# A change to a kernel

A Trainium2 kernel in raw Bass. Each change is traced through the code before it is run; then its result is given, and at the end why.

## The inputs

From the reference program:

~~~python
kernel_name = 'mk_gnn_resnorm_d1_gnn_r8_35aaa1'
_drawn_inputs = setup_inputs
def setup_inputs(seed: int=0):
    np.random.seed(seed)
    _w = jnp.asarray
    def _rec_inputs():
        import jax
        import jax.numpy as jnp
        _gk = jax.random.key(seed)
        x = -0.0005121 + 1.001 * jax.random.normal(jax.random.fold_in(_gk, 1), (6250, 64), jnp.float32)
        src = jax.random.randint(jax.random.fold_in(_gk, 2), (200000,), 0, 6250, jnp.int32)
        dst = jax.random.randint(jax.random.fold_in(_gk, 3), (200000,), 0, 6250, jnp.int32)
        _o = jnp.argsort(dst, stable=True)
        src = src[_o]
        dst = dst[_o]
        edge_attr_64 = -9.77346e-05 + 0.999888 * jax.random.normal(jax.random.fold_in(_gk, 12), (200000, 64), jnp.float32)
        return (x, src, dst, edge_attr_64)
    x, src, dst, edge_attr_64 = _rec_inputs()
    def _L0_gnn_setup():
        import jax, jax.numpy as jnp
        import numpy as np
        N_NODES = 6250
        N_EDGES = 100000
        D_EDGE = 64
        D_NODE = 64
        D_IN = 2 * D_EDGE + D_NODE
        D_HID = 256
        D_OUT = 64
        key = jax.random.key(seed)
        ks = jax.random.split(key, 6)
        node_feat = jax.random.normal(ks[0], (N_NODES, D_NODE), dtype=jnp.float32)
        edge_feat = jax.random.normal(ks[1], (N_EDGES, D_EDGE), dtype=jnp.float32)
        senders = jax.random.randint(ks[2], (N_EDGES,), 0, N_NODES, dtype=jnp.int32)
        receivers = jax.random.randint(ks[3], (N_EDGES,), 0, N_NODES, dtype=jnp.int32)
        W1 = jax.random.normal(ks[4], (D_IN, D_HID), dtype=jnp.float32) * (1.0 / np.sqrt(D_IN))
        b1 = jnp.zeros((D_HID,), dtype=jnp.float32)
        W2 = jax.random.normal(ks[5], (D_HID, D_OUT), dtype=jnp.float32) * (1.0 / np.sqrt(D_HID))
        b2 = jnp.zeros((D_OUT,), dtype=jnp.float32)
        return {'node_feat': node_feat, 'edge_feat': edge_feat, 'senders': senders, 'receivers': receivers, 'W1': W1, 'b1': b1, 'W2': W2, 'b2': b2}
    _L0_gnn_all = _L0_gnn_setup()
    _L0_gnn_in = {k: v for k, v in _L0_gnn_all.items() if k in ('W1', 'b1', 'W2', 'b2')}
    del _L0_gnn_all
    return {'x': x, 'src': src, 'dst': dst, 'edge_attr_64': edge_attr_64, 'L0_gnn_W1': _L0_gnn_in['W1'], 'L0_gnn_b1': _L0_gnn_in['b1'], 'L0_gnn_W2': _L0_gnn_in['W2'], 'L0_gnn_b2': _L0_gnn_in['b2']}
def setup_inputs(seed=0):
    import zlib
    import numpy as np
    out = dict(_drawn_inputs(seed))
    spreads = {'L0_gnn_b1': (0.0, 0.355), 'L0_gnn_b2': (0.0, 0.281)}
    factors = {}
    for name, (base, spread) in spreads.items():
        noise = np.random.default_rng([zlib.crc32(name.encode()), seed]).standard_normal(out[name].shape)
        drawn = base * np.exp(spread * noise) if base else spread * noise
        out[name] = jnp.asarray(drawn.astype(out[name].dtype))
    for name, factor in factors.items():
        out[name] = (out[name] * factor).astype(out[name].dtype)
    return out
~~~

## The kernel

This version passes the check below. Parts that the changes do not touch are left out, as marked.

~~~python
from contextlib import ExitStack
import concourse.bass as bass
from concourse import mybir
from concourse.alu_op_type import AluOpType as ALU
N_NODES = 6250
N_EDGES = 200000
D = 64
D_HID = 256
P = 128
EPS = 1e-05
COLS = 16
QUAD = 4
QUADS = COLS // QUAD
CHUNK = P * COLS
N_CHUNKS = -(-N_EDGES // CHUNK)
LAST_EDGES = N_EDGES - (N_CHUNKS - 1) * CHUNK
LAST_PARTS = LAST_EDGES // COLS
PAD = CHUNK - LAST_EDGES
PAIRS = N_CHUNKS // 2
assert N_CHUNKS % 2 == 0 and LAST_EDGES % COLS == 0 and PAD <= LAST_EDGES
OUT_TABLES = 4
TABLE_ROWS = 6400
SPARE = N_NODES
ZERO_TIMES = 5
assert TABLE_ROWS >= N_NODES + P and TABLE_ROWS % P == 0
NT = N_NODES // P
N_TILES = NT + 1
REST = N_NODES - NT * P
GT = 4
assert NT % (2 * GT) == 0
SHARE = 5
SHARE_FROM = COLS - SHARE
GROUP_BLOCKS = 7
GROUP_NODES = GROUP_BLOCKS * P
NODE_GROUPS = -(-N_NODES // GROUP_NODES)
UNITS = 6
SHARE_CHUNKS = N_CHUNKS - 2 - NODE_GROUPS * UNITS
SHARE_PAIRS = SHARE_CHUNKS // 2
UNIT_TILES = SHARE_CHUNKS // UNITS
SLOT_W = 3 * D + 2
OH_BUFS = 3
assert SHARE_CHUNKS % 2 == 0 and SHARE_CHUNKS % UNITS == 0 and UNIT_TILES % OH_BUFS == 0
assert NODE_GROUPS * GROUP_NODES <= TABLE_ROWS
ALL_TABLES = OUT_TABLES + 1
POW = 60
def build(nc, x, src, dst, edges, w1, b1, w2, b2, consts, out):
# ... lines 47 to 49 left out
    ACT = mybir.ActivationFunctionType
    AX = mybir.AxisListType
    fp16 = mybir.dt.float16
    out_tab = nc.dram_tensor("out_tables", (ALL_TABLES * TABLE_ROWS, D), fp32, kind="Internal").ap()
    slot_tab = nc.dram_tensor("slot_tiles", (NODE_GROUPS, P, SHARE_CHUNKS * SLOT_W), bf16, kind="Internal").ap()
    in_tab = nc.dram_tensor("in_table", (TABLE_ROWS, D), fp32, kind="Internal").ap()
    with ExitStack() as ctx:
        def sb(name, shape, dt=fp32):
            return ctx.enter_context(nc.sbuf_tensor(name, shape, dt))
        def ps(name, shape):
            return ctx.enter_context(nc.psum_tensor(name, shape, fp32))
        def sem(name):
            return ctx.enter_context(nc.semaphore(name))
# ... lines 63 to 110 left out
        with ExitStack() as early:
            def sb_early(name, shape, dt=fp32):
                return early.enter_context(nc.sbuf_tensor(name, shape, dt))
# ... lines 114 to 121 left out
            node_hi_i = sb_early("node_hi_i", [P, SHARE_CHUNKS, SHARE], i32)
        with ExitStack() as middle:
            def sb_middle(name, shape, dt=fp32):
                return middle.enter_context(nc.sbuf_tensor(name, shape, dt))
            to_slot = [sb_middle(f"to_slot{b}", [P, SHARE, GROUP_NODES], bf16) for b in range(2)]
            slots_out = [sb_middle(f"slots_out{b}", [P, NODE_GROUPS, SLOT_W], bf16) for b in range(2)]
            slots_in = [sb_middle(f"slots_in{b}", [P, UNIT_TILES, SLOT_W], bf16) for b in range(2)]
            to_node = [sb_middle(f"to_node{k}", [P, GROUP_NODES], bf16) for k in range(OH_BUFS)]
            slot_rel = [sb_middle(f"slot_rel{b}", [P, UNIT_TILES]) for b in range(2)]
            group_sum = sb_middle("group_sum", [P, GROUP_BLOCKS, D])
        with ExitStack() as late:
            def sb_late(name, shape, dt=fp32):
                return late.enter_context(nc.sbuf_tensor(name, shape, dt))
            tabs = [sb_late(f"tabs{b}", [P, ALL_TABLES, GT * D]) for b in range(2)]
            xT = [sb_late(f"xT{b}", [D, GT * P]) for b in range(2)]
            y = sb_late("y", [P, GT, D])
            y_sum = sb_late("y_sum", [P, GT, D])
            hid = sb_late("hid", [P, 2, GT * P])
        room = sb("room", [P, 12200])
        w1io = sb("w1io", [P, D_HID])
        w1x = sb("w1x", [D, D_HID])
        w2s = sb("w2s", [P, 2, 2 * D])
        b1s = sb("b1s", [P, 2])
        b2s = sb("b2s", [P, D])
        xs = sb("xs", [P, N_TILES, D])
        bank = [ps(f"bank{n}", [P, 512]) for n in range(8)]
        ps_nodes = bank[0]
        ps_pay = bank[1]
        ps_win = bank[2]
        ps_winT = bank[3][0:D, 0:P]
        ps_share = bank[4:8]
        s_cst = sem("s_cst")
        s_row = [sem(f"s_row{n}") for n in range(2)]
        s_w = sem("s_w")
        s_x = sem("s_x")
        s_xz = sem("s_xz")
        s_one = sem("s_one")
        s_zero = sem("s_zero")
        s_pad = sem("s_pad")
        s_pre = sem("s_pre")
        s_tp = sem("s_tp")
        s_te = sem("s_te")
        s_b = sem("s_b")
        s_f = [sem(f"s_f{n}") for n in range(2)]
        s_lo_rows = sem("s_lo_rows")
        s_hi_rows = sem("s_hi_rows")
        s_feat = [sem(f"s_feat{b}") for b in range(2)]
        s_hi = sem("s_hi")
        s_rest = sem("s_rest")
        s_mid = sem("s_mid")
        s_lo = sem("s_lo")
        s_nodes = sem("s_nodes")
        s_same = sem("s_same")
        s_hot = sem("s_hot")
        s_rel = sem("s_rel")
        s_pay = sem("s_pay")
        s_quad = sem("s_quad")
        s_ev = sem("s_ev")
        s_wsum = sem("s_wsum")
        s_wT = sem("s_wT")
        s_wadd = sem("s_wadd")
        s_rep = sem("s_rep")
        s_tgt = sem("s_tgt")
        s_free = sem("s_free")
        s_tab = [sem(f"s_tab{k}") for k in range(OUT_TABLES)]
        s_in = sem("s_in")
        s_inl = sem("s_inl")
        s_in_ready = sem("s_in_ready")
        s_inT = sem("s_inT")
        s_ranks = sem("s_ranks")
        s_nodes_in = sem("s_nodes_in")
        s_to_slot = sem("s_to_slot")
        s_slot = sem("s_slot")
        s_slot_ev = sem("s_slot_ev")
        s_slot_out = [sem(f"s_slot_out{b}") for b in range(2)]
        s_slot_in = [sem(f"s_slot_in{b}") for b in range(2)]
        s_slot_rel = sem("s_slot_rel")
        s_to_node = sem("s_to_node")
        s_tile = sem("s_tile")
        s_sums = sem("s_sums")
        s_flush = sem("s_flush")
        s_share_out = sem("s_share_out")
        s_tail = sem("s_tail")
        s_ina = sem("s_ina")
        s_agg = sem("s_agg")
        GROUPS = NT // GT
        x_out = [sb(f"x_out{b}", [P, GT, 2 * D]) for b in range(2)]
        stats = sb("stats", [P, GT, 6])
        mv = sb("mv", [P, GT, 2])
        var_eps = sb("var_eps", [P, GT])
        minus_half = sb("minus_half", [P, GT])
        in_now = sb("in_now", [P, D])
        rstd = sb("rstd", [P, GT])
        s_load = [sem(f"s_load{b}") for b in range(2)]
        s_sum = sem("s_sum")
        s_xg = sem("s_xg")
        s_nt = sem("s_nt")
        s_cat = sem("s_cat")
        s_h = sem("s_h")
        s_relu = sem("s_relu")
        s_o = sem("s_o")
        s_y = sem("s_y")
        s_yb = sem("s_yb")
        s_st = sem("s_st")
        s_ag = sem("s_ag")
        s_mv = sem("s_mv")
        s_rs = sem("s_rs")
        s_ln = sem("s_ln")
        s_out = sem("s_out")
        PRE_FLAG = 24
        W_LOADS = 5
        block = ctx.enter_context(nc.Block())
        class Mode:
            def __init__(self, n, cols=COLS, window=False, share=False, sums=False, only=0):
                self.n, self.cols, self.window, self.share, self.sums, self.only = n, cols, window, share, sums, only
                self.quads = [(QUAD * q, min(QUAD, cols - QUAD * q)) for q in range(-(-cols // QUAD))]
        SHARING = Mode(0, SHARE_FROM, window=True, share=True)
        SUMMING = Mode(0, window=True, sums=True)
        PLAIN = Mode(0, window=True)
        BY_DST = Mode(1)
        SHARE_BY_SRC = Mode(0, only=SHARE_FROM)
        SHARE_QUADS = len(SHARING.quads)
        assert SHARE_QUADS % 2 == 1
        def quad_no(c, mode):
            return SHARE_QUADS * c if mode is SHARING else QUADS * c - (QUADS - SHARE_QUADS) * SHARE_CHUNKS
        def quad_buf(q, b, mode):
            return (b + q) % 2 if mode is SHARING else q % 2
        def main_loop(e, pair, before_group=None, after_group=None):
            with e.Fori(0, SHARE_PAIRS) as i:
                pair(i, SHARING, None)
            with e.Fori(0, NODE_GROUPS) as g:
                if before_group:
                    before_group(g)
                with e.Fori(0, UNITS // 2) as k:
                    pair(g * (UNITS // 2) + k + SHARE_PAIRS, SUMMING, (g, k))
                if after_group:
                    after_group(g)
            pair(PAIRS - 1, PLAIN, None)
        row_view = [v[0:(N_CHUNKS - 1) * CHUNK].rearrange("(c k) -> c k", k=CHUNK) for v in (src, dst)]
        ROUNDS = -(-NODE_GROUPS // 2)
        PRE_RANKS = 19
        def unit_tiles(q):
            return range(UNIT_TILES * q // QUADS, UNIT_TILES * (q + 1) // QUADS)
        TB = 5
        TBATCH = [(n, a, min(a + TB, COLS)) for n in range(2) for a in range(0, COLS, TB)]
        BATCHES = len(TBATCH) // 2
        def tiles_of(t, g, lead=0):
            if isinstance(g, int) and g == GROUPS:
                return t[lead + NT * P:lead + (NT + 1) * P, :]
            return t[bass.ds(g * (GT * P) + lead, GT * P), :].rearrange("(p t) d -> p (t d)", t=GT)
        def tiles_in(g):
            return 1 if isinstance(g, int) and g == GROUPS else GT
        def tile_cols(t, g, n):
            return t[:, bass.ds(g * GT, n), :]
        def all_groups(e, group):
            with e.Fori(0, GROUPS // 2 - 1) as j:
                for b in range(2):
                    group(j, 2 * j + b, b)
            for g in range(GROUPS - 2, GROUPS + 1):
                group(g // 2, g, g % 2)
        @block.sync
        def _(e):
# ... lines 284 to 291 left out
            def load_chunks(pair, first_chunk, last_pair):
                for b in range(2):
                    c = first_chunk + b
                    e.wait_ge(s_rest, c + 1)
                    if last_pair and b == 1:
                        e.wait_ge(s_pad, 1 if first_chunk == N_CHUNKS - 2 else 2)
                        e.dma_start(feat[b][0:LAST_PARTS, :, :],
                                    edges[(N_CHUNKS - 1) * CHUNK:N_EDGES, :].rearrange(
                                        "(p j) d -> p j d", j=COLS)).then_inc(s_feat[b], 16)
                    else:
                        at = (2 * pair + b) * CHUNK
                        e.dma_start(feat[b][:, :, :],
                                    edges[bass.ds(at, CHUNK), :].rearrange(
                                        "(p j) d -> p j d", j=COLS)).then_inc(s_feat[b], 16)
            def load_pair(i, mode, at):
                if mode is not SUMMING:
                    load_chunks(i, 2 * i, mode is PLAIN)
                    return
                g, k = at
# ... lines 311 to 313 left out
                for b in range(2):
                    u = UNITS * g + 2 * k + b
                    e.wait_ge(s_tile, UNIT_TILES * (u + 1) + 1)
                    e.dma_start(slots_in[b][:, :, :].rearrange("p t w -> p (t w)"),
# ... lines 318 to 321 left out
            with e.Fori(0, NODE_GROUPS) as g:
                with e.Fori(0, UNITS // 2) as k:
                    load_pair(g * (UNITS // 2) + k + SHARE_PAIRS, SUMMING, (g, k))
            load_pair(PAIRS - 1, PLAIN, None)
            e.wait_ge(s_pre, PRE_FLAG)
            again = e.value_load(flag_i[0:1, 0:1], min_val=0, max_val=1)
            with e.If(again > 0):
                with e.Fori(PAIRS, 2 * PAIRS - 1) as i:
                    load_chunks(i - PAIRS, 2 * i, False)
                load_chunks(PAIRS - 1, 2 * (2 * PAIRS - 1), True)
                with e.Fori(2 * PAIRS, 2 * PAIRS + SHARE_PAIRS) as i:
                    load_chunks(i - 2 * PAIRS, 2 * i, False)
# ... lines 334 to 336 left out
            def load_group(g, b):
                n = tiles_in(g)
                for k in range(ALL_TABLES):
                    e.dma_start(tabs[b][:, k, 0:n * D], tiles_of(out_tab, g, k * TABLE_ROWS)).then_inc(s_load[b], 16)
            def group(j, g, b):
                if not isinstance(g, int) or g + 2 <= GROUPS:
                    e.wait_ge(s_sum, g + 1)
                    load_group(g + 2, b)
                e.wait_ge(s_ln, g + 1)
                if isinstance(g, int) and g == GROUPS:
                    e.dma_start(out[NT * P:N_NODES, :], xs[0:REST, NT, :]).then_inc(s_out, 16)
                else:
                    e.dma_start(tiles_of(out, g), tile_cols(xs, g, GT).rearrange("p r d -> p (r d)")).then_inc(s_out, 16)
            e.wait_ge(s_agg, 1)
# ... lines 351 to 357 left out
        def _(e):
# ... lines 359 to 362 left out
            def clear(table, s):
                e.dma_start(table.rearrange("(p t r) d -> p t (r d)", p=P, t=ZERO_TIMES),
                            zeros[:, :, :].to_broadcast([P, ZERO_TIMES, zeros.shape[2]])).then_inc(s, 16)
# ... lines 366 to 368 left out
            def uses(k, cols):
                return len(range(k, cols, OUT_TABLES))
            def add_chunk(c, b, mode):
                e.wait_ge(s_tgt, c + 1)
                for t in range(mode.cols):
                    if t % QUAD == 0:
                        e.wait_ge(s_ev, quad_no(c, mode) + t // QUAD + 3)
                    at = bass.IndirectOffsetOnAxis(ap=target[b][:, t:t + 1], axis=0)
                    if mode.window:
                        k, turn = t % OUT_TABLES, t // OUT_TABLES + 1
                        if mode is SHARING:
                            before_it = uses(k, SHARE_FROM) * c + turn
                        else:
                            before_it = uses(k, COLS) * c + (
                                turn - (uses(k, COLS) - uses(k, SHARE_FROM)) * SHARE_CHUNKS)
                        e.wait_ge(s_tab[k], 16 * before_it)
                        e.nop(nofuse=True)
                        e.indirect_dma_start(out_tab, at, payload[b][:, t, :], None,
                                             element_offset=k * TABLE_ROWS * D, compute_op=ALU.add).then_inc(s_tab[k], 16)
                    else:
                        e.wait_ge(s_in, 16 * (COLS * (c - N_CHUNKS) + t + 1))
                        e.nop(nofuse=True)
                        e.indirect_dma_start(in_tab if mode is BY_DST else out_tab, at, payload[b][:, t, :], None,
                                             compute_op=ALU.add).then_inc(s_in, 16)
                    if t == QUAD - 1:
                        e.sem_inc(s_free, 1)
            def add_pair(i, mode, at):
                for b in range(2):
                    add_chunk(2 * i + b, b, mode)
# ... lines 398 to 411 left out
            def group(j, g, b):
                e.wait_ge(s_ag, g + 1)
                e.nop(nofuse=True)
                e.tensor_tensor(rstd[:, 0:tiles_in(g)], var_eps[:, 0:tiles_in(g)], minus_half[:, 0:tiles_in(g)],
                                ALU.pow).then_inc(s_rs, 1)
            all_groups(e, group)
        @block.scalar
        def _(e):
# ... lines 420 to 443 left out
            def split_hi(i, c, b):
                e.wait_ge(s_feat[b], 16 * (i + 1))
                e.wait_ge(s_quad, QUADS * c + 1)
                e.activation(parts[b][:, :, 1:1 + D], feat[b][:, :, :], ACT.Copy).then_inc(s_hi, 1)
            def split_mid(c, b):
                e.wait_ge(s_rest, c + 3)
                e.activation(parts[b][:, :, 1 + D:1 + 2 * D], rest[b][:, :, :], ACT.Copy).then_inc(s_mid, 1)
            def chunk(i, c, b, mode, ahead):
                if ahead:
                    split_hi(i + b, c + 1, 1 - b)
                if mode.share:
                    e.activation(parts[b][:, SHARE_FROM:COLS, 1 + 3 * D:1 + SLOT_W],
                                 share_nodes[:, bass.ds(c, 1), :, :].rearrange("p a k w -> p (a k) w"),
                                 ACT.Copy).then_inc(s_nodes_in, 1)
                e.wait_ge(s_free, c + 1)
                for q, (t, n) in enumerate(mode.quads):
                    e.wait_ge(s_pay, quad_no(c, mode) + q + 1)
                    quad = ps_pay[:, 0:n * (D + 1)].rearrange("p (t d) -> p t d", d=D + 1)
                    e.activation(payload[b][:, t:t + n, :], quad[:, :, 1:D + 1], ACT.Copy)
                    e.activation(weights[b][:, t:t + n], quad[:, :, 0], ACT.Copy).then_inc(s_ev, 1)
                    if ahead and q == 0:
                        split_mid(c + 1, 1 - b)
                if mode.share:
                    e.wait_ge(s_slot_out[b], 16 * (i + 1))
                    for r in range(ROUNDS):
                        e.wait_ge(s_slot, ROUNDS * c + r + 1)
                        n = min(2, NODE_GROUPS - 2 * r)
                        e.activation(slots_out[b][:, 2 * r:2 * r + n, :],
                                     ps_share[r % 2][:, 0:n * SLOT_W].rearrange("p (g w) -> p g w", w=SLOT_W),
                                     ACT.Copy).then_inc(s_slot_ev, 1)
                    e.wait_ge(s_slot_ev, ROUNDS * c + ROUNDS + 2)
                    e.dma_start(slot_tab[:, :, bass.ds(c * SLOT_W, SLOT_W)].rearrange("g p w -> p g w"),
                                slots_out[b][:, :, :]).then_inc(s_slot_out[b], 16)
            def chunk_pair(i, mode, at):
                for b in range(2):
                    chunk(i, 2 * i + b, b, mode, mode is not PLAIN or b == 0)
            def store_group(g):
                e.wait_ge(s_flush, g + 2)
                e.dma_start(out_tab[bass.ds(g * GROUP_NODES + OUT_TABLES * TABLE_ROWS, GROUP_NODES), :].rearrange(
                    "(a p) d -> p a d", p=P), group_sum[:, :, :]).then_inc(s_share_out, 16)
            def prologue(pair):
                split_hi(pair, 2 * pair, 0)
                split_mid(2 * pair, 0)
# ... lines 487 to 490 left out
            with e.If(again > 0):
# ... lines 492 to 496 left out
                for b in range(2):
                    chunk(2 * PAIRS - 1, 4 * PAIRS - 2 + b, b, BY_DST, b == 0)
                prologue(2 * PAIRS)
                with e.Fori(2 * PAIRS, 2 * PAIRS + SHARE_PAIRS - 1) as i:
                    chunk_pair(i, SHARE_BY_SRC, None)
                for b in range(2):
                    chunk(2 * PAIRS + SHARE_PAIRS - 1, 2 * (2 * PAIRS + SHARE_PAIRS - 1) + b, b, SHARE_BY_SRC, b == 0)
            e.sem_inc(s_tail, 1)
            def out_of_transposes(g, b):
                n = tiles_in(g) * P
                e.wait_ge(s_nt, g + 1)
                e.activation(aggT[D:2 * D, bass.ds(g * (GT * P), n)], bank[b][D:2 * D, 0:n], ACT.Copy)
                e.activation(xT[b][:, 0:n], bank[b][0:D, 0:n], ACT.Copy).then_inc(s_cat, 1)
            def group(j, g, b):
                n = tiles_in(g) * P
                e.wait_ge(s_o, g + 1)
                for m in range(2):
                    e.wait_ge(s_h, 2 * g + m + 1)
                    e.activation(hid[:, m, 0:n], bank[4 + m][:, 0:n], ACT.Relu,
                                 bias=b1s[:, m:m + 1]).then_inc(s_relu, 1)
                if not isinstance(g, int) or g < GROUPS:
                    out_of_transposes(g + 1, 1 - b)
            e.wait_ge(s_w, 16 * W_LOADS)
# ... lines 520 to 522 left out
        def _(e):
            steps = [0]
            def step(ins):
                steps[0] += 1
                ins.then_inc(s_pre, 1)
                e.wait_ge(s_pre, steps[0])
# ... lines 529 to 534 left out
            step(e.memset(win_at[:, :], 0))
            for s, first in ((s_wsum, 2), (s_wadd, 1), (s_rest, 2), (s_y, 2), (s_o, 1), (s_quad, QUADS + 1),
                             (s_tile, 2 * UNIT_TILES + 1), (s_slot_ev, 2), (s_flush, 1), (s_share_out, 16),
                             (s_slot_out[0], 16), (s_slot_out[1], 16)):
# ... lines 539 to 564 left out
            e.wait_ge(s_one, 6)
            share = cols_f[0][:, 0:SHARE_CHUNKS, SHARE_FROM:COLS]
            whole = [P, SHARE_CHUNKS * SHARE]
            step(e.tensor_copy(node_i[:, :, :], share))
            step(e.tensor_scalar(node_hi_i[:, :, :], node_i[:, :, :], 0x1F80, None, ALU.bitwise_and))
            e.tensor_copy(share_nodes[:, :, :, 0], node_hi_i[:, :, :])
# ... lines 571 to 606 left out
            def split_rest(c, b):
                e.wait_ge(s_hi, c + 1)
                e.tensor_tensor(rest[b][:, :, :], feat[b][:, :, :], parts[b][:, :, 1:1 + D],
                                ALU.subtract).then_inc(s_rest, 1)
            def split_lo(c, b):
                e.wait_ge(s_mid, c + 1)
                e.tensor_tensor(parts[b][:, :, 1 + 2 * D:1 + 3 * D], rest[b][:, :, :],
                                parts[b][:, :, 1 + D:1 + 2 * D], ALU.subtract).then_inc(s_lo, 1)
            def add_window(c, b, d):
                at = e.value_load(win_at[0:1, bass.ds(d, 1)], min_val=0, max_val=N_NODES)
                e.wait_ge(s_wT, c + 1)
                e.wait_ge(s_wadd, c + 2)
                e.tensor_tensor(aggT[0:D, bass.ds(at, P)], aggT[0:D, bass.ds(at, P)], ps_winT,
                                ALU.add).then_inc(s_wadd, 1)
            def tiles_to_nodes(u, b, tiles):
                for i in tiles:
                    e.wait_ge(s_tile, UNIT_TILES * u + i + 2 - OH_BUFS + 2 * UNIT_TILES)
                    e.nop(nofuse=True)
                    e.tensor_scalar(to_node[i % OH_BUFS][:, :], iota_h[:, :], slot_rel[b][:, i:i + 1], None,
                                    ALU.is_equal).then_inc(s_to_node, 1)
            def chunk(c, b, d, mode, ahead, group, u):
                if mode.window:
                    e.wait_ge(s_quad, QUADS * c + 1)
                    e.tensor_scalar(rel[b][:, :], cols_f[1][:, bass.ds(d, 1), :].rearrange("p a j -> p (a j)"),
                                    off_base[:, bass.ds(d, 1)], None, ALU.subtract).then_inc(s_rel, 1)
                for q in range(QUADS):
                    e.wait_ge(s_quad, QUADS * c + q + 4)
                    if q < len(mode.quads):
                        t, n = mode.quads[q]
                        e.wait_ge(s_nodes, quad_no(c, mode) + q + 1)
                        own = cols_f[mode.n][:, bass.ds(d, 1), t:t + n].rearrange(
                            "p a (j k) -> p (a j) k", k=1).to_broadcast([P, n, P])
                        e.tensor_tensor(same[quad_buf(q, b, mode)][:, 0:n, :],
                                        ps_nodes[:, 0:n * P].rearrange("p (j k) -> p j k", k=P),
                                        own, ALU.is_equal).then_inc(s_same, 1)
                    if mode.window:
                        if q == 0:
                            e.wait_ge(s_rel, c + 1)
                        for j in range(QUAD):
                            hot = e.tensor_scalar(onehot[q % 2][:, j, :], iota_bf[:, :],
                                                  rel[b][:, QUAD * q + j:QUAD * q + j + 1], None, ALU.is_equal)
                        hot.then_inc(s_hot, 1)
                    if mode.share and q < 3:
                        for k in range(2 * q, min(2 * q + 2, SHARE)):
                            last = e.tensor_scalar(to_slot[b][:, k, :], iota_h[:, :],
                                                   slot[:, bass.ds(c, 1), k:k + 1].rearrange("p a k -> p (a k)"),
                                                   None, ALU.is_equal)
                        if q == 2:
                            last.then_inc(s_to_slot, 1)
                    if mode.sums:
                        if q == 0:
                            e.wait_ge(s_slot_in[b], group[1])
                            e.nop(nofuse=True)
                            e.scalar_tensor_tensor(slot_rel[b][:, :], slots_in[b][:, :, 3 * D],
                                                   group_first[:, bass.ds(group[0], 1)], slots_in[b][:, :, 3 * D + 1],
                                                   ALU.subtract, ALU.add).then_inc(s_slot_rel, 1)
                            e.wait_ge(s_slot_rel, u + 1)
                        tiles_to_nodes(u, b, unit_tiles(q))
                    if ahead and q == 0:
                        split_rest(c + 1, 1 - b)
                    if mode.window and q == 1:
                        add_window(c, b, d)
                    if ahead and q == 2:
                        split_lo(c + 1, 1 - b)
                e.wait_ge(s_ev, quad_no(c, mode) + len(mode.quads) + 2)
                e.wait_ge(s_free, c + 1)
                n = mode.cols
                e.tensor_scalar(repeated[:, 0:n], weights[b][:, 0:n], unweight, 2.5, ALU.mult, ALU.is_ge).then_inc(s_rep, 1)
                e.wait_ge(s_rep, c + 1)
                first = mode.only
                ins = e.scalar_tensor_tensor(target[b][:, first:n], repeated[:, first:n], spare_row[:, 0:1],
                                             cols_f[mode.n][:, bass.ds(d, 1), first:n].rearrange("p a j -> p (a j)"),
                                             ALU.mult, ALU.max)
                if first:
                    ins = e.tensor_copy(target[b][:, 0:first], spare_row[:, 0:1].to_broadcast([P, first]))
                ins.then_inc(s_tgt, 1)
                if mode.window:
                    e.wait_ge(s_quad, QUADS * c + 9)
                    e.tensor_reduce(win_sum[b][:, :], ps_win[:, 0:3 * D].rearrange("p (k d) -> p d k", k=3),
                                    AX.X, ALU.add).then_inc(s_wsum, 1)
            def pad(c):
                e.wait_ge(s_rest, c + 1)
                e.memset(feat[1][64:P, :, :], 0.0).then_inc(s_pad, 1)
            def chunk_pair(i, mode, at, less=0):
                if mode is PLAIN:
                    pad(2 * i + 1)
                for b in range(2):
                    g, k = at or (0, 0)
                    chunk(2 * i + b, b, 2 * i + b - less, mode, mode is not PLAIN or b == 0,
                          at and (g, (UNITS // 2 * g + k + 1) * 16), UNITS * g + 2 * k + b)
            def flush(g):
                e.wait_ge(s_sums, g + 1)
                e.wait_ge(s_share_out, 16 * (g + 1))
                for k in range(4):
                    n = min(2, GROUP_BLOCKS - 2 * k)
                    last = e.tensor_reduce(group_sum[:, 2 * k:2 * k + n, :],
                                           ps_share[k][:, 0:n * 3 * D].rearrange("p (a k d) -> p a d k", k=3, d=D),
                                           AX.X, ALU.add)
                last.then_inc(s_flush, 1)
            def prologue(c):
                split_rest(c, 0)
                split_lo(c, 0)
            prologue(0)
            main_loop(e, chunk_pair, after_group=flush)
            add_window(N_CHUNKS, 0, N_CHUNKS)
            again = e.value_load(flag_i[0:1, 0:1], min_val=0, max_val=1)
            with e.If(again > 0):
                e.wait_ge(s_hi_rows, 1)
                e.tensor_scalar(part_i[:, :], rows_i[1][:, :], 0x1F80, None, ALU.bitwise_and).then_inc(s_lo_rows, 1)
                e.wait_ge(s_lo_rows, 2)
                e.tensor_tensor(rows_lo[1][:, :], rows_i[1][:, :], part_i[:, :], ALU.subtract).then_inc(s_lo_rows, 1)
                prologue(2 * PAIRS)
                with e.Fori(PAIRS, 2 * PAIRS - 1) as i:
                    chunk_pair(i, BY_DST, None, N_CHUNKS)
                pad(4 * PAIRS - 1)
                for b in range(2):
                    chunk(4 * PAIRS - 2 + b, b, N_CHUNKS - 2 + b, BY_DST, b == 0, None, 0)
                prologue(4 * PAIRS)
                with e.Fori(2 * PAIRS, 2 * PAIRS + SHARE_PAIRS - 1) as i:
                    chunk_pair(i, SHARE_BY_SRC, None, 2 * N_CHUNKS)
                for b in range(2):
                    c = 2 * (2 * PAIRS + SHARE_PAIRS - 1) + b
                    chunk(c, b, c - 2 * N_CHUNKS, SHARE_BY_SRC, b == 0, None, 0)
                e.wait_ge(s_wadd, N_CHUNKS + 3)
                with e.Fori(0, N_TILES) as i:
                    e.wait_ge(s_inT, i + 1)
                    cols = aggT[0:D, bass.ds(i * P, P)]
                    e.tensor_tensor(cols, cols, bank[0][0:D, 0:P], ALU.add).then_inc(s_ina, 1)
                e.wait_ge(s_ina, N_TILES + 1)
            e.wait_ge(s_wadd, N_CHUNKS + 3)
            e.sem_inc(s_in_ready, 1)
            e.sem_inc(s_tail, 1)
            def sum_tables(j, g, b):
                n = tiles_in(g)
                e.tensor_copy(x_out[b][:, 0:n, 0:D], tile_cols(xs, g, n)).then_inc(s_xg, 1)
                e.wait_ge(s_load[b], 16 * ALL_TABLES * (j + 1))
                e.tensor_reduce(x_out[b][:, 0:n, D:2 * D],
                                tabs[b][:, :, 0:n * D].rearrange("p k (r d) -> p r d k", d=D),
                                AX.X, ALU.add).then_inc(s_sum, 1)
            def group(j, g, b):
# ... lines 747 to 759 left out
                e.wait_ge(s_st, g + 1)
                e.nop(nofuse=True)
                for t in range(n):
                    last = e.bn_aggr(mv[:, t, :], stats[:, t, :])
                last.then_inc(s_mv, 1)
                e.wait_ge(s_mv, g + 1)
                e.tensor_scalar(var_eps[:, 0:n], mv[:, 0:n, 1], EPS, None, ALU.add).then_inc(s_ag, 1)
                if not isinstance(g, int) or g + 2 <= GROUPS:
                    sum_tables(j + 1, g + 2, b)
                e.wait_ge(s_rs, g + 1)
# ... lines 770 to 779 left out
        def _(e):
            for w, (n, a, z) in enumerate(TBATCH):
                if w == 0:
                    e.wait_ge(s_cst, 16)
                if a == 0:
                    e.wait_ge(s_f[n], 1)
                if w >= 4:
                    e.wait_ge(s_te, w - 3)
                for j in range(a, z):
                    last = e.transpose(bank[w % 4][:, (j - a) * N_CHUNKS:(j - a + 1) * N_CHUNKS],
                                       rows_f[n][:, j::COLS], ident[0:N_CHUNKS, 0:N_CHUNKS])
                last.then_inc(s_tp, 1)
            e.wait_ge(s_one, 6)
            e.wait_ge(s_pre, 7)
            e.matmul(bank[4][:, 0:N_CHUNKS], ones[0:N_CHUNKS, :], diag[:, :], start=True, stop=True)
            e.matmul(bank[5][:, 0:1], ones[0:N_CHUNKS, :], wide[:, :], start=True, stop=True).then_inc(s_b, 1)
            e.wait_ge(s_pre, PRE_RANKS)
            counts = before[:, :, SHARE, :]
            e.matmul(bank[6][:, 0:SHARE_CHUNKS * NODE_GROUPS], above_bf[:, :], counts, start=True, stop=True)
            e.matmul(bank[7][:, 0:SHARE_CHUNKS * NODE_GROUPS], ones_bf[:, :], counts, start=True, stop=True).then_inc(s_ranks, 1)
            e.wait_ge(s_te, 2 * BATCHES)
            e.wait_ge(s_pre, PRE_FLAG)
            def window_to_columns(c, b):
                e.wait_ge(s_wsum, c + 2)
                e.wait_ge(s_wadd, c + 2)
                e.nop(nofuse=True)
                e.transpose(ps_winT, win_sum[1 - b][:, :], ident).then_inc(s_wT, 1)
            def spread(d, q, n):
                row = ident_bf[0:N_CHUNKS, bass.ds(d, 1)].to_broadcast([N_CHUNKS, P])
                for k, part in enumerate((rows_hi[n], rows_lo[n])):
                    v = part[:, :].rearrange("c (p q j) -> c q j p", q=QUADS, j=QUAD)
                    last = e.matmul(ps_nodes[:, :], row, v[:, q, :, :], start=(k == 0), stop=(k == 1))
                last.then_inc(s_nodes, 1)
            def slot_round(c, b, r):
                e.wait_ge(s_slot_ev, ROUNDS * c + r + 1)
                if r == 0:
                    e.wait_ge(s_to_slot, c + 1)
                    e.wait_ge(s_nodes_in, c + 1)
                for g in range(2 * r, min(2 * r + 2, NODE_GROUPS)):
                    o = g % 2 * SLOT_W
                    for k in range(SHARE):
                        last = e.matmul(ps_share[r % 2][:, o:o + SLOT_W], to_slot[b][:, k, g * P:(g + 1) * P],
                                        parts[b][:, SHARE_FROM + k, 1:], start=(k == 0), stop=(k == SHARE - 1))
                last.then_inc(s_slot, 1)
            def sum_tile(u, b, i):
                e.wait_ge(s_to_node, UNIT_TILES * u + i + 1)
                for a in range(GROUP_BLOCKS):
                    last = e.matmul(ps_share[a // 2][:, a % 2 * 3 * D:(a % 2 + 1) * 3 * D],
                                    to_node[i % OH_BUFS][:, a * P:(a + 1) * P], slots_in[b][:, i, 0:3 * D],
                                    start=False, stop=False)
                last.then_inc(s_tile, 1)
            def zero_sums(g):
                e.wait_ge(s_flush, g + 1)
                e.wait_ge(s_slot_ev, ROUNDS * SHARE_CHUNKS + 2)
                for k in range(4):
                    e.matmul(ps_share[k][:, 0:6 * D], nothing[:, 0:P], nothing[:, :], start=True, stop=False)
            def end_sums(g):
                for k in range(4):
                    last = e.matmul(ps_share[k][:, 0:6 * D], nothing[:, 0:P], nothing[:, :], start=False, stop=True)
                last.then_inc(s_sums, 1)
            def chunk(c, b, d, mode, u):
                spread(d, 0, mode.n)
                e.wait_ge(s_lo, c + 1)
                for q in range(QUADS):
                    if q < len(mode.quads):
                        t0, n = mode.quads[q]
                        e.wait_ge(s_same, quad_no(c, mode) + q + 1)
                        if q + 1 < len(mode.quads):
                            spread(d, q + 1, mode.n)
                        e.wait_ge(s_ev, quad_no(c, mode) + q + 2)
                        for j in range(n):
                            t = t0 + j
                            o = j * (D + 1)
                            w = same[quad_buf(q, b, mode)][:, j, :]
                            e.matmul(ps_pay[:, o:o + D + 1], w, parts[b][:, t, 0:1 + D], start=True, stop=False)
                            for k in (1, 2):
                                last = e.matmul(ps_pay[:, o + 1:o + D + 1], w,
                                                parts[b][:, t, 1 + k * D:1 + (k + 1) * D], start=False, stop=(k == 2))
                        last.then_inc(s_pay, 1)
                    if mode.window and q == 0:
                        window_to_columns(c, b)
                    if mode.share and q == QUADS - 1:
                        for r in range(ROUNDS):
                            slot_round(c, b, r)
                    if mode.sums:
                        for i in unit_tiles(q):
                            sum_tile(u, b, i)
                    if mode.window:
                        e.wait_ge(s_hot, QUADS * c + q + 1)
                        for j in range(QUAD):
                            t = QUAD * q + j
                            last = e.matmul(ps_win[:, 0:3 * D], onehot[q % 2][:, j, :], parts[b][:, t, 1:1 + 3 * D],
                                            start=(t == 0), stop=(t == COLS - 1))
                        last.then_inc(s_quad, 1)
                    else:
                        e.drain().then_inc(s_quad, 1)
            def chunk_pair(i, mode, at, less=0):
                g, k = at or (0, 0)
                for b in range(2):
                    chunk(2 * i + b, b, 2 * i + b - less, mode, UNITS * g + 2 * k + b)
            e.wait_ge(s_hi_rows, 1)
            e.wait_ge(s_lo_rows, 1)
            main_loop(e, chunk_pair, before_group=zero_sums, after_group=end_sums)
            window_to_columns(N_CHUNKS, 0)
            again = e.value_load(flag_i[0:1, 0:1], min_val=0, max_val=1)
            with e.If(again > 0):
                e.wait_ge(s_hi_rows, 2)
                e.wait_ge(s_lo_rows, 3)
                with e.Fori(PAIRS, 2 * PAIRS) as i:
                    chunk_pair(i, BY_DST, None, N_CHUNKS)
                with e.Fori(2 * PAIRS, 2 * PAIRS + SHARE_PAIRS) as i:
                    chunk_pair(i, SHARE_BY_SRC, None, 2 * N_CHUNKS)
                with e.Fori(0, N_TILES) as i:
                    e.wait_ge(s_inl, 16 * i + 16)
                    e.wait_ge(s_ina, i + 1)
                    e.nop(nofuse=True)
                    e.transpose(bank[0][0:D, 0:P], in_now[:, :], ident).then_inc(s_inT, 1)
            e.sem_inc(s_tail, 1)
            def transposes(g, b):
                e.wait_ge(s_sum, g + 1)
                e.wait_ge(s_xg, g + 1)
                n = tiles_in(g)
                for t in range(n):
                    last = e.transpose(bank[b][:, t:n * P:n], x_out[b][:, t, :], ident)
                last.then_inc(s_nt, 1)
            def group(j, g, b):
                n = tiles_in(g)
                e.wait_ge(s_cat, g + 1)
                for m in range(2):
                    h = bank[4 + m][:, 0:n * P]
                    e.matmul(h, w1io[:, m * P:(m + 1) * P], aggT[:, bass.ds(g * (GT * P), n * P)],
                             start=True, stop=False)
                    e.matmul(h, w1x[:, m * P:(m + 1) * P], xT[b][:, 0:n * P], start=False, stop=True).then_inc(s_h, 1)
                if not isinstance(g, int) or g < GROUPS:
                    transposes(g + 1, 1 - b)
                e.wait_ge(s_relu, 2 * g + 2)
                e.wait_ge(s_y, g + 1)
                for t in range(n):
                    for m in range(2):
                        last = e.matmul(bank[6 + b][:, t * P:(t + 1) * P], hid[:, m, t:n * P:n], w2s[:, m, :],
                                        start=(m == 0), stop=(m == 1))
                last.then_inc(s_o, 1)
            e.wait_ge(s_x, 32)
            e.wait_ge(s_w, 16 * W_LOADS)
            e.wait_ge(s_in_ready, 1)
            transposes(0, 0)
            all_groups(e, group)
def kernel(x, src, dst, edge_attr_64, L0_gnn_W1, L0_gnn_b1, L0_gnn_W2, L0_gnn_b2):
    import numpy as np
    from concourse import bacc
    from concourse.bass_utils import run_bass_kernel_spmd
    part = np.arange(P, dtype=np.float32)[:, None]
    consts = np.concatenate([np.eye(P, dtype=np.float32), np.tile(part.T, (P, 1)),
                             np.exp2(POW - part), np.exp2(part - POW), part, (part < part.T),
                             np.tile(np.arange(GROUP_NODES), (P, 1)),
                             np.tile(np.arange(NODE_GROUPS + 1) * GROUP_NODES, (P, 1)),
                             np.tile(np.arange(NODE_GROUPS) * P, (P, 1))], axis=1).astype(np.float32)
    inputs = {"x": x, "src": src, "dst": dst, "edge_attr": edge_attr_64, "w1": L0_gnn_W1, "b1": L0_gnn_b1,
              "w2": L0_gnn_W2, "b2": L0_gnn_b2, "consts": consts}
    arrays = {f"in_{k}": np.ascontiguousarray(v) for k, v in inputs.items()}
    nc = bacc.Bacc("TRN2", target_bir_lowering=False, num_devices=1)
    args = [nc.dram_tensor(k, v.shape, mybir.dt.from_np(v.dtype), kind="ExternalInput").ap()
            for k, v in arrays.items()]
    out = nc.dram_tensor("out", (N_NODES, D), mybir.dt.float32, kind="ExternalOutput").ap()
# ... lines 944 to 947 left out
~~~

## The check

Each version is built for the chip and then run in the instruction-level simulator with its race detector on. The run must end, and the outputs must be finite and agree with the reference within bounds. A version can fail by a data race, a semaphore race, a deadlock, NaN or inf, wrong values, a read of memory that it has not written, or a refusal by the build. The simulator fills memory that was never written with NaN and refuses most reads of bytes that still belong to an earlier tile.

## Change 1, to the kernel above

~~~diff
--- before.py
+++ after.py
@@ -176,6 +176,7 @@
         s_rel = sem("s_rel")
         s_pay = sem("s_pay")
         s_quad = sem("s_quad")
+        s_win = sem("s_win")
         s_ev = sem("s_ev")
         s_wsum = sem("s_wsum")
         s_wT = sem("s_wT")
@@ -681,7 +682,7 @@
                     ins = e.tensor_copy(target[b][:, 0:first], spare_row[:, 0:1].to_broadcast([P, first]))
                 ins.then_inc(s_tgt, 1)
                 if mode.window:
-                    e.wait_ge(s_quad, QUADS * c + 9)
+                    e.wait_ge(s_win, c + 1)
                     e.tensor_reduce(win_sum[b][:, :], ps_win[:, 0:3 * D].rearrange("p (k d) -> p d k", k=3),
                                     AX.X, ALU.add).then_inc(s_wsum, 1)
             def pad(c):
@@ -837,8 +838,9 @@
                 for k in range(4):
                     last = e.matmul(ps_share[k][:, 0:6 * D], nothing[:, 0:P], nothing[:, :], start=False, stop=True)
                 last.then_inc(s_sums, 1)
-            def chunk(c, b, d, mode, u):
-                spread(d, 0, mode.n)
+            def chunk(c, b, d, mode, u, more):
+                if not mode.window:
+                    spread(d, 0, mode.n)
                 e.wait_ge(s_lo, c + 1)
                 for q in range(QUADS):
                     if q < len(mode.quads):
@@ -858,27 +860,32 @@
                         last.then_inc(s_pay, 1)
                     if mode.window and q == 0:
                         window_to_columns(c, b)
-                    if mode.share and q == QUADS - 1:
-                        for r in range(ROUNDS):
-                            slot_round(c, b, r)
-                    if mode.sums:
-                        for i in unit_tiles(q):
-                            sum_tile(u, b, i)
                     if mode.window:
                         e.wait_ge(s_hot, QUADS * c + q + 1)
                         for j in range(QUAD):
                             t = QUAD * q + j
                             last = e.matmul(ps_win[:, 0:3 * D], onehot[q % 2][:, j, :], parts[b][:, t, 1:1 + 3 * D],
                                             start=(t == 0), stop=(t == COLS - 1))
-                        last.then_inc(s_quad, 1)
+                        last.then_inc(s_win if q == QUADS - 1 else s_quad, 1)
+                        if q == QUADS - 1:
+                            if more:
+                                spread(d + 1, 0, mode.n)
+                            if mode.share:
+                                for r in range(ROUNDS):
+                                    slot_round(c, b, r)
+                            e.nop(nofuse=True).then_inc(s_quad, 1)
+                        if mode.sums:
+                            for i in unit_tiles(q):
+                                sum_tile(u, b, i)
                     else:
                         e.drain().then_inc(s_quad, 1)
             def chunk_pair(i, mode, at, less=0):
                 g, k = at or (0, 0)
                 for b in range(2):
-                    chunk(2 * i + b, b, 2 * i + b - less, mode, UNITS * g + 2 * k + b)
+                    chunk(2 * i + b, b, 2 * i + b - less, mode, UNITS * g + 2 * k + b, mode is not PLAIN or b == 0)
             e.wait_ge(s_hi_rows, 1)
             e.wait_ge(s_lo_rows, 1)
+            spread(0, 0, 0)
             main_loop(e, chunk_pair, before_group=zero_sums, after_group=end_sums)
             window_to_columns(N_CHUNKS, 0)
             again = e.value_load(flag_i[0:1, 0:1], min_val=0, max_val=1)
~~~

### Trace

1. The diff, in order.
 - A new semaphore `s_win`.
 - The DVE `win_sum` reduction waits `s_win >= c + 1` instead of `s_quad >= QUADS * c + 9`; it reads `ps_win` (bank 2).
 - PE `chunk` gains `more`; in window modes it no longer begins with `spread(d, 0, ...)`, which writes `ps_nodes` (bank 0).
 - `slot_round` moves from before the q=3 window matmuls to after them. `sum_tile` moves behind the window matmuls of each q.
 - The q=3 window matmul increments `s_win`. The fourth `s_quad` increment moves to `e.nop(nofuse=True)`, behind `spread(d + 1, 0, ...)` and the slot rounds.
 - `chunk_pair` passes `more`, and `spread(0, 0, 0)` stands before `main_loop`.

2. Constants: N_CHUNKS = 98, NODE_GROUPS = 7, SHARE_CHUNKS = 98 - 2 - 42 = 54, UNIT_TILES = 9, ROUNDS = 4. Chunks 0..53 are SHARING, 54..95 SUMMING, 96 and 97 PLAIN. `s_quad` starts at 5 and still gains 4 per chunk: after chunk c it is 4c + 9. Per q, `unit_tiles` gives 2, 2, 2, 3 tiles.

3. Does `s_win` count right? One window chunk gives one increment, on the matmul of q=3. Chunk 0 gives 1, wanted 1; chunk 54 gives 55, wanted 55; chunk 97 gives 98, wanted 98. The increment is attached to the engine instruction and PE matmuls complete in program order, so all sixteen window products are in. The next write of `ps_win` comes after `window_to_columns(c + 1, ...)`, which waits `s_wsum >= c + 3`, that is 2 + (c + 1) reductions. This closes.

4. Is each q=0 spread issued once, for the right chunk? `spread(0, 0, 0)` serves chunk 0, and chunk c supplies d = c + 1. Chunk 53 supplies 54, chunk 95 supplies 96, chunk 96 (b = 0, `more` true) supplies 97, and chunk 97 supplies none. All window modes have n = 0. BY_DST and SHARE_BY_SRC keep their own spread through `if not mode.window`. The index never exceeds 97, inside the columns of `ident_bf`. `s_nodes` receives the same sequence of increments.

5. Does the early spread overwrite bank 0 too soon? Its last reader is the DVE comparison of the last quad. PE passed `s_same >= quad_no(c, mode) + q + 1` for that quad, at q=2 in SHARING and q=3 otherwise. For the first spread, the transposes into bank 0 were waited out by `s_te >= 2 * BATCHES`. No overlap.

6. Can the moved blocks lock up? `slot_round(c, b, 0)` needs `s_to_slot >= c + 1`, given by DVE at q=2, and `s_nodes_in >= c + 1`, given by ACT early in chunk c. Later rounds need evacuations ACT performs after its three payload quads, all produced already. In SUMMING, the write of `to_node` i waits for tile i - 3: (19 + 9u + i + 1) - 3 = 9u + i + 17, the waited value. Tile 5, in q=2, waits for tile 2, in q=1; tile 8 waits for tile 5, which PE issues in q=2. Chunk u + 1 tile 0 waits for tile 6, which PE issues in q=3 without needing anything of the next chunk. No cycle. Each group still zeroes its sums before its first tile and ends them after tile 8.

7. What does the fourth `s_quad` increment now prove? It sits on a nop. The Trainium skill's PSUM page says a nop is a sequencer instruction: it waits only for earlier instructions to be dispatched, and its increment is not a completion signal. Every consumer of value 4c + 9 must therefore be checked for another order.

8. Consumer one: DVE in chunk c + 1 at q=1 waits 4(c+1) + 5 = 4c + 9 and overwrites `onehot[1]`, read by the q=3 window matmuls of chunk c. Before that write it also waits `s_nodes >= quad_no(c + 1) + 2`. That increment belongs to `spread(d, 1)` of chunk c + 1, a later PE matmul, and PE completes in order. Thus the q=3 products are finished and this use closes.

9. Consumer two: ACT `split_hi` of chunk c + 2 waits `s_quad >= 4(c+2) + 1 = 4c + 9`, then writes `parts[b][:, :, 1:1 + D]`. For SHARING, c = 0: before reaching `split_hi` for chunk 2, ACT finished its chunk 0, including `e.wait_ge(s_slot, ROUNDS * c + r + 1)` for r = 0..3. Those increments are on slot matmuls issued after the q=3 window matmuls. Both reads of `parts[0]`, window and slot, are complete. `split_mid` follows on ACT, and `split_lo` follows `s_mid`. SHARING closes.

10. The same consumer in SUMMING, c = 54, b = 0. The PE lines at q=3 are pay matmuls with `s_pay`, then four `e.matmul(ps_win[:, 0:3 * D], onehot[1][:, j, :], parts[0][:, t, 1:1 + 3 * D])` for t = 12..15, then `spread(55, 0, 0)`, then the nop raising `s_quad` to 225, then tiles 6..8. ACT at the start of chunk 55 runs `split_hi(..., 56, 0)`, waiting 4·56 + 1 = 225, and writes columns 1..64 of all sixteen slots of `parts[0]`. These bytes are what the window matmuls read.

11. Does another wait order them? ACT's last PE-related wait in chunk 54 is `s_pay` of q=3, which comes before the window matmuls. The slot waits exist only under `mode.share`. `s_feat` is a DMA of edges: its load waits `s_rest`, which DVE raises in chunk 54 or earlier after reading `feat`, and says nothing of q=3 reads. `s_free` and `s_ev` concern payloads. `split_hi` does not wait for `s_win`, `s_nodes` of the next chunk, or `s_tile`. Before the change, the value 225 was raised by the t = 15 matmul itself; now the nop can raise it while the four window matmuls and the spread are queued or running. The read of `parts[0]` by PE and the write by ACT are left unordered.

12. A side question: can the nop's increment overtake that of q=2 in chunk 54? PE's q=3 waits for `s_same`, `s_ev` and `s_hot` prove the q=2 payloads and the q=1 window products, but no wait there proves the q=2 window matmul complete. But DVE's chunk 55 wait for 4·55 + 4 = 224 comes after its own wait for `s_win` at 55, which proves the q=2 window matmul complete, so the nop does not stand in for it there. In SHARING the wait `s_slot_ev` for r = 2 proves round 0 of the same chunk evacuated, so q=2 is done.

13. The fault begins at chunk 54 and recurs through the SUMMING chunks, with chunk 95's q=3 reads against chunk 97's split as the last pair. The counts, the banks and the early spread hold, so deadlock and wrong indexing are unlikely. The forecast is a data race on `parts`: ACT `split_hi` against the q=3 window matmuls, because the nop's increment is no completion signal. A pass remains possible if the checker treats the nop as ordered behind the matmuls on its engine.

Verdict before the run: it fails with a data race (chance of passing: 30 in 100).

### Result

The version failed with a data race.

~~~text
RaceCondition: Single-core race (core 0)
WRITE(parts0) without proper synchronization with prior op READ(parts0) which is PE instruction #5066, but this WRITE is only synchronized with PE instructions through #5065.
Prior Instruction I-4587 :  PE Matmult wait:S[s_hot]>=R[PE_tmp_4584] out=[dt.float32@bank2_set:[[512, 128], [1, 192]]] in=[dt.bfloat16@parts0_set+2341:[[3120, 128], [1, 192]], dt.bfloat16@onehot1_set:[[512, 128], [1, 128]]] start_tensor_calc=False stop_tensor_calc=False tile_size=(128, 128) tile_position=(0, 0) 
Current Instruction I-2058 : ACT Activation wait:S[s_quad]>=R[Activation_tmp_2055] out=[dt.bfloat16@parts0_set+1:[[3120, 128], [195, 16], [1, 64]]] in=[dt.float32@feat0_set:[[1024, 128], [1, 1024]], 0, 1, 0] func=ActivationFunctionType.Copy  update:S[s_hi]++1
~~~

## Trying a fix

Steps 10 and 11 found it: element 2341 = 12 * 195 + 1 is t = 12 in `parts0`, and ACT's `s_quad`-gated write is `split_hi`. The count at q=3 should prove completion for `split_hi`. A drain there covers window and slot reads for every waiter.

~~~diff
--- before.py
+++ after.py
@@ -874,5 +874,5 @@
                                 for r in range(ROUNDS):
                                     slot_round(c, b, r)
-                            e.nop(nofuse=True).then_inc(s_quad, 1)
+                            e.drain().then_inc(s_quad, 1)
                         if mode.sums:
                             for i in unit_tiles(q):
~~~

The drain raises `s_quad` only after the q=3 window matmuls, the early spread and any slot rounds finish, so `split_hi` and the `onehot` writes follow their reads, and q=2 is counted first. Each chunk still gives four increments. The drained work needs nothing that waits for this increment, so no deadlock is expected. `s_win` and `s_tile` keep their own matmul increments. A hidden second race in the moved tiles is the remaining risk, judged small. Chance of passing: 86 in 100.

The patched version passed the check.

The run confirms that the drain removes the reported race and that the counts end without a deadlock; the patched version was not run on a chip. It cures the fault. Outside SHARING an increment tied to the last window matmul would do, so the drain also waits for `spread(d + 1, 0, mode.n)`. It gives up PE's overlap of those matmuls with the `sum_tile` work behind them. No other printed place needs mending.

## Why change 1 failed

The deciding rule is the Trainium skill's PSUM page: a nop waits only for dispatch of earlier instructions, so its increment proves no completion, while a drain waits for the engine to go idle. Before the change, `last.then_inc(s_quad, 1)` on the last window matmul of q=3 protected these reads, with the slot rounds ahead of it. By that page a chip could also overwrite `parts` while it is being read; not run on a chip.

The trace in hindsight. The forecast was right; steps 10 and 11 decided it.

Counting PE matmuls and transposes places the report: 38 before `main_loop`, 54·91 in SHARING, 4 in `zero_sums`, then 109 in chunk 54 up to the last q=3 payload matmul. That makes 5065, which is what `s_pay` proved to ACT, and the next matmul is the one reported.

Step 13's "last pair", chunks 95 and 97, is false: that pair is ordered. DVE reaches `pad(2 * i + 1)` for chunk 97 only after its wait for `s_win` at 96, which proves chunk 95's window matmuls complete. The load of chunk 97 waits for `s_pad`, and ACT's split for chunk 97 waits for that load through `s_feat[1]`. The last unordered pair is chunk 94's q=3 reads against chunk 96's split.

The repeat flag adds no later pair. Before the split for chunk 98, ACT has waited for the `s_pay` increments of chunk 97, on matmuls issued after chunk 96's window matmuls. ACT's `split_mid` for chunk 98, which comes before the split for chunk 99, waits for an `s_rest` increment that DVE gives only after its wait for `s_win` at 98, and that proves chunk 97's window matmuls complete. ACT's call for chunk 98 is likely among the left-out lines, and it is not known whether the check took this path.

The result settles step 13's doubt: the checker does not order the nop behind the matmuls. Step 9 holds: `s_slot` protects SHARING, and the report falls in the first SUMMING chunk. No semaphore race was reported; in the patched version PE's `s_quad` increments sit on in-order matmuls or a drain.

To carry over. When a semaphore increment moves from a matmul to a trailing nop, list every consumer of that value in every mode and check whether another wait proves the matmuls complete; here, for `split_hi`, `s_slot` did so in SHARING, and nothing did for the reads of most chunks from 54 to 94 in SUMMING.
